# A change to a kernel

A Trainium2 kernel in Tile. Each change is traced through the code before it is run; then its result is given, and at the end why.

## The inputs

From the reference program:

~~~python
kernel_name = 'mk_conv_attn_hybrid_d2_conv_nchw128_c3f0bf'
~~~

The reference program's inputs, by name, type and shape:

~~~text
x: float32 [4, 128, 64, 64]
L0_conv_Wq: float32 [2, 4, 32, 128]
L0_conv_Wk: float32 [2, 4, 32, 128]
L0_conv_Wv: float32 [2, 4, 32, 128]
L0_conv_Wo: float32 [2, 4, 128, 32]
L0_conv_cpe_w: float32 [128, 1, 3, 3]
L0_conv_cpe_b: float32 [128]
L0_conv_ln_g: float32 [1, 128, 1, 1]
L0_conv_ln_b: float32 [1, 128, 1, 1]
L1_attn_W: float32 [384, 128]
L1_attn_b: float32 [384]
L1_ffn_W: float32 [128, 128]
L1_ffn_V: float32 [128, 128]
L1_ffn_gamma: float32 [128]
L1_ffn_beta: float32 [128]
~~~

## The kernel

This version passes the check below. Parts that the changes do not touch are left out, as marked.

~~~python
import math
from contextlib import ExitStack
import concourse.bass as bass
import concourse.tile as tile
from concourse import mybir
from concourse.masks import make_identity
from concourse._compat import with_exitstack
F32 = mybir.dt.float32
BF16 = mybir.dt.bfloat16
AF = mybir.ActivationFunctionType
ALU = mybir.AluOpType
AX = mybir.AxisListType
PSUM = bass.MemoryType.PSUM
P = 128
B, H, W = 4, 64, 64
T = H * W
WS = 16
NB = H // WS
WT = WS * WS
BR, HEADS, HD = 2, 4, 32
KR = 2
BLOCKS = ((0, 6, 0), (6, 10, 4), (10, 16, 8))
BAND = WS * W
NCH = BAND // P
BIG = 1.0e30
LAM = 0.5
SEGS = 128
SEG = T // SEGS
NH = 2 * NB
HSEGS = SEGS // NH
WARM = 11
TOL = 5e-7
TINY, HUGE = 1e-30, 1e30
QROWS = 4
NQT = WS // QROWS
QT = QROWS * WS
QKEY0 = (0, 2, 6, 8)
@with_exitstack
def conv_attn_hybrid(ctx: ExitStack, tc: tile.TileContext, ins: dict, out: bass.AP):
    nc = tc.nc
    fast = ExitStack()
    const = fast.enter_context(tc.tile_pool(name="const", bufs=1))
    dram = fast.enter_context(tc.tile_pool(name="dram", bufs=1, space=bass.MemoryType.DRAM))
    dram4 = fast.enter_context(tc.tile_pool(name="dram4", bufs=4, space=bass.MemoryType.DRAM))
    resd = [dram.tile([P, 2 * NB, BAND // 2], F32, name=f"resd{b}") for b in range(B)]
    def loaded(name, shape, dt=F32, src=None, eng=None):
        t = const.tile(shape, dt, name=name)
        (eng or nc.sync).dma_start(t, ins[name] if src is None else src)
        return t
    ident = const.tile([P, P], F32, name="ident")
    make_identity(nc, ident)
    ones = const.tile([P, P], F32, name="ones")
    nc.vector.memset(ones, 1.0)
    zeros = const.tile([P, P], BF16, name="zeros")
    nc.vector.memset(zeros, 0.0)
    causal = const.tile([P, P], F32, name="causal")
# ... lines 57 to 66 left out
    mhalf = const.tile([P, NCH], F32, name="mhalf")
    nc.vector.memset(mhalf, -0.5)
    ln_g = loaded("ln_g", [P, 1], eng=nc.scalar)
    ln_b = loaded("ln_b", [P, 1], eng=nc.scalar)
    cpe_w = loaded("cpe_w", [P, 9], eng=nc.scalar)
    cpe_b = loaded("cpe_b", [P, 1], eng=nc.scalar)
    wqT = loaded("wqT", [P, BR * P], eng=nc.scalar)
    wkT = loaded("wkT", [P, BR * P], eng=nc.scalar)
    wvT = loaded("wvT", [P, BR * P], eng=nc.scalar)
    mask_k = loaded("mask_k", [P, P], BF16, eng=nc.scalar)
    mask_q = loaded("mask_q", [P, BR * WT], BF16, eng=nc.scalar)
    pad_c = loaded("pad_c", [P, 16], eng=nc.scalar)
    woT = loaded("woT", [P, BR, P], eng=nc.scalar)
    awT = loaded("awT", [P, 3 * P], eng=nc.scalar)
    ab = loaded("ab", [P, 3], eng=nc.scalar)
    abv = loaded("abv", [P, P], src=ins["abv"].partition_broadcast(P), eng=nc.scalar)
    fwT = loaded("fwT", [P, P], eng=nc.scalar)
    fvT = loaded("fvT", [P, P], eng=nc.scalar)
    gamma = loaded("gamma", [P, 1], eng=nc.scalar)
    beta = loaded("beta", [P, 1], eng=nc.scalar)
    nc.vector.tensor_scalar(cpe_w[:, 4:5], cpe_w[:, 4:5], 1.0, None, ALU.add)
    rect = math.sqrt(1.0 + LAM * LAM * (BR - 1))
    nc.vector.tensor_scalar(woT[:, 0], woT[:, 0], 1.0 / rect, None, ALU.mult)
    nc.vector.tensor_scalar(woT[:, 1], woT[:, 1], LAM / rect, None, ALU.mult)
    ab1 = const.tile([P, 2], F32, name="ab1")
    nc.vector.tensor_scalar(ab1, ab[:, :2], 1.0, None, ALU.add)
    dmax = const.tile([P, 16], F32, name="dmax")
    nc.vector.memset(dmax, 1.0)
    dmin = const.tile([P, 16], F32, name="dmin")
    nc.vector.memset(dmin, 1.0)
    v1s = []
    for i in range(2):
        t = const.tile([P, 4, P + 1], F32, name=f"v1_{i}")
        nc.vector.memset(t, 1.0)
        v1s.append(t)
    stats = const.tile([P, B * T // 512, 6], F32, name="stats")
    wx = const.tile([P, B, NH, SEG, HSEGS], F32, name="wx")
    main = ExitStack()
    p1 = main.enter_context(tc.tile_pool(name="p1", bufs=1))
    p2 = main.enter_context(tc.tile_pool(name="p2", bufs=2))
    p3 = main.enter_context(tc.tile_pool(name="p3", bufs=3))
    px = main.enter_context(tc.tile_pool(name="px", bufs=3))
    p6 = main.enter_context(tc.tile_pool(name="p6", bufs=6))
    ps = main.enter_context(tc.tile_pool(name="ps", bufs=8, space=PSUM))
    class InOrder:
        def __init__(self, engine):
            self.engine = engine
        def __getattr__(self, name):
            op = getattr(self.engine, name)
            return lambda *a, **k: tc.keep_in_program_order(op(*a, **k))
    pe, dve, act, pool = map(InOrder, (nc.tensor, nc.vector, nc.scalar, nc.gpsimd))
    def bank():
        return ps.tile([P, 512], F32, tag="bank", name="bank")
    def run(g):
        for _ in g:
            pass
    bands = [(b, wi) for b in range(B) for wi in range(NB)]
    scale = HD ** -0.5
    def measured(pieces, eps):
        n = len(pieces)
        st = p3.tile([P, 4, 6], F32, tag="st", name="st")
        mv = p3.tile([P, 4, 2], F32, tag="mv", name="mv")
        for j, piece in enumerate(pieces):
            dve.bn_stats(st[:, j, :], piece)
        for j in range(n):
            dve.bn_aggr(mv[:, j, :], st[:, j, :])
        rs = p3.tile([P, 4], F32, tag="rs", name="rs")
        pool.tensor_scalar(rs[:, :n], mv[:, :n, 1], eps, 1.0, ALU.add, ALU.mult)
        pool.tensor_tensor(rs[:, :n], rs[:, :n], mhalf[:, :n], ALU.pow)
        return pieces, mv, rs
    def normed(found, tiles, tag):
        pieces, mv, rs = found
        xn = tiles.tile([P, 4, P], F32, tag=tag, name=tag)
        for j, piece in enumerate(pieces):
            dve.tensor_scalar(
                xn[:, j, :], piece, mv[:, j, 0:1], rs[:, j : j + 1], ALU.subtract, ALU.mult
            )
        return xn
    def turned(xn, j0, n):
        tps = bank()
        for j in range(n):
            pe.transpose(tps[:, j * P : (j + 1) * P], xn[:, j0 + j, :], ident)
        return tps
    xin = {}
    ypads = {}
    y2s = {}
    heads = {}
    def load_head(n):
        b, wi = bands[n]
        heads[n] = p1.tile([P, P], F32, tag="head", name="head")
        nc.sync.dma_start(heads[n], ins["xt"][b, wi, :, 0, :])
    def load(n):
        b, wi = bands[n]
        xin[n] = p3.tile([P, NCH, P], F32, tag="xin", name="xin")
        nc.sync.dma_start(xin[n], ins["xt"][b, wi])
    def padded(n):
        if n not in ypads:
            ypads[n] = p2.tile([P, WS + 2, W + 2], F32, tag="ypad", name="ypad")
        return ypads[n]
    def norm_rows(n):
        b, wi = bands[n]
        y = padded(n)
        below = wi < NB - 1
        first, end = (0 if wi == 0 else 1), NCH + below
        def evict(dst, src):
            act.activation(dst, src, AF.Identity, bias=ln_b, scale=ln_g)
        groups = [(0, 4), (4, 8), (8, 9)] if wi == 0 else [(1, 5), (5, end)]
        found = None
        for g in range(len(groups) + 1):
            if g:
                j0, j1 = groups[g - 1]
                xn = normed(found, p2, "xf")
            if g < len(groups):
                found = measured(
                    [xin[n][:, j, :] if j < NCH else heads.pop(n + 1) for j in range(*groups[g])],
                    1e-6,
                )
            if g:
                rows = turned(xn, 0, j1 - j0)[:, : (j1 - j0) * P]
                rows = rows.rearrange("p (r w) -> p r w", w=W)
                k1 = min(2 * j1 + 1, WS + 2)
                evict(y[:, 2 * j0 + 1 : k1, 1 : W + 1], rows[:, : k1 - 2 * j0 - 1, :])
                if j1 > NCH:
                    evict(padded(n + 1)[:, 1:3, 1 : W + 1], rows[:, 2 * (NCH - j0) :, :])
            yield
        ks = slice(1, WS + 1 + below)
        pool.tensor_copy(y[:, ks, 0:1], y[:, ks, 1:2])
        pool.tensor_copy(y[:, ks, W + 1 :], y[:, ks, W : W + 1])
        if wi == 0:
            pool.tensor_copy(y[:, 0, :], y[:, 1, :])
        if below:
            pool.tensor_copy(padded(n + 1)[:, 0, :], y[:, WS, :])
        else:
            pool.tensor_copy(y[:, WS + 1, :], y[:, WS, :])
    def taps(y2, y, c0, width):
        for tap in range(9):
            dy, dx = divmod(tap, 3)
            src = y[:, dy : dy + WS, c0 + dx : c0 + dx + width]
            if tap == 0:
                act.activation(y2, src, AF.Identity, bias=cpe_b, scale=cpe_w[:, 0:1])
            else:
                dve.scalar_tensor_tensor(
                    y2, src, cpe_w[:, tap : tap + 1], y2, ALU.mult, ALU.add
                )
            if tap % 8:
                yield
    def convolve_first():
        y = ypads.pop(0)
        for half in range(2):
            y2w = p2.tile([P, 2, WT], F32, tag="y2w", name="y2w")
            for k in range(2):
                y2 = y2w[:, k, :].rearrange("p (r c) -> p r c", c=WS)
                run(taps(y2, y, (2 * half + k) * WS, WS))
            y2s[0, half] = y2w
    def convolve(n, half):
        y = ypads[n] if half == 0 else ypads.pop(n)
        y2 = p2.tile([P, WS, 2 * WS], F32, tag="y2", name="y2")
        yield from taps(y2, y, half * 2 * WS, 2 * WS)
        y2w = p2.tile([P, 2, WT], F32, tag="y2w", name="y2w")
        act.copy(
            y2w.rearrange("p n (r c) -> p n r c", c=WS),
            y2.rearrange("p r (n c) -> p n r c", c=WS),
        )
        y2s[n, half] = y2w
    def window_inputs(w, n, wj):
        y2 = y2s[n, wj // 2][:, wj % 2, :]
        for name, wT in (("q", wqT), ("k", wkT)):
            pps = bank()
            for br in range(BR):
                pe.matmul(
                    pps[:, br * WT : (br + 1) * WT],
                    wT[:, br * P : (br + 1) * P],
                    y2,
                    start=True,
                    stop=True,
                )
            w[name] = p2.tile([P, BR * WT], F32, tag=name, name=name)
            act.copy(w[name], pps)
            yield
        vps = bank()
        v_sb = p2.tile([P, 3, BR * P], F32, tag="v_sb", name="v_sb")
        for e in range(2):
            pe.matmul(
                vps[:, e * 256 : (e + 1) * 256],
                y2[:, e * P : (e + 1) * P],
                wvT,
                start=True,
                stop=True,
            )
        act.copy(v_sb[:, 0::2, :], vps.rearrange("p (e t) -> p e t", e=2))
        nc.sync.dma_start(v_sb[:64, 1, :], v_sb[64:, 0, :])
        nc.sync.dma_start(v_sb[64:, 1, :], v_sb[:64, 2, :])
        w["v"] = v_sb
        yield
    pieces = [(br, n) for br in range(BR) for n in range(len(BLOCKS))]
    def spans(br, n):
        r0, r1, key0 = BLOCKS[n]
        return slice(br * WT + r0 * WS, br * WT + r1 * WS), br * WT + key0 * WS
    def logits(w):
        sps = [bank() for _ in range(HEADS)]
        for h in range(HEADS):
            rows = slice(h * HD, (h + 1) * HD)
            pe.matmul(sps[h], mask_k[rows], mask_q[rows], start=True, stop=False)
        for br, n in pieces:
            cols, k0 = spans(br, n)
            for h in range(HEADS):
                rows = slice(h * HD, (h + 1) * HD)
                pe.matmul(
                    sps[h][:, cols],
                    w["k"][rows, k0 : k0 + P],
                    w["q"][rows, cols],
                    start=False,
                    stop=(br, n) == pieces[-1],
                )
        for h in range(HEADS):
            es = p2.tile([P, BR * WT], F32, tag=f"es{h}", name=f"es{h}")
            act.activation(es, sps[h], AF.Exp, scale=scale)
            w["es", h] = es
    def weighted(w):
        ops, dps = bank(), bank()
        for h in range(HEADS):
            rows = slice(h * HD, (h + 1) * HD)
            pe.matmul(dps[rows], ones[:, :HD], w["es", h], start=True, stop=True)
        den = p1.tile([P, BR * WT], F32, tag="den", name="den")
        act.copy(den, dps)
        dc = p2.tile([P, 16], F32, tag="dc", name="dc")
        nc.sync.dma_start(dc, den[::HD, :])
        yield
        for br, n in pieces:
            cols, _ = spans(br, n)
            for h in range(HEADS):
                rows = slice(h * HD, (h + 1) * HD)
                c0 = br * P + h * HD
                pe.matmul(
                    ops[rows, cols],
                    w["v"][:, n, c0 : c0 + HD],
                    w["es", h][:, cols],
                    start=(br, n) == pieces[0],
                    stop=(br, n) == pieces[-1],
                )
        o_sb = p1.tile([P, BR * WT], F32, tag="o_sb", name="o_sb")
        act.copy(o_sb, ops)
        dve.tensor_tensor(dc, dc, pad_c, ALU.add)
        rc = p2.tile([P, 16], F32, tag="rc", name="rc")
        dve.reciprocal(rc, dc)
        dve.tensor_tensor(dmax, dmax, dc, ALU.max)
        dve.tensor_tensor(dmin, dmin, dc, ALU.min)
        rd = dram4.tile([HEADS, BR * WT], F32, tag="rd", name="rd")
        nc.sync.dma_start(rd.rearrange("h (a e) -> (h a) e", e=16), rc)
        rden = p1.tile([P, BR * WT], F32, tag="rden", name="rden")
        nc.sync.dma_start(rden, rd.unsqueeze(1).to_broadcast([HEADS, HD, BR * WT]))
        w["o"], w["rden"] = o_sb, rden
        yield
    oTs = {}
    def scaled(n, wj, w):
        if wj == 0:
            oTs[n] = p1.tile([P, BR, WS, W], F32, tag="oT", name="oT")
        pool.tensor_tensor(
            oTs[n][:, :, :, wj * WS : (wj + 1) * WS],
            w["o"].rearrange("p (a r c) -> p a r c", a=BR, c=WS),
            w["rden"].rearrange("p (a r c) -> p a r c", a=BR, c=WS),
            ALU.mult,
        )
    states = {}
    class Half:
        def __init__(self, n, s):
            self.n, self.s = n, s
            self.b, self.hb = bands[n][0], 2 * bands[n][1] + s
    def output0(h):
        oT = oTs[h.n].rearrange("p a r c -> p a (r c)")
        h.x = px.tile([P, 4, P], F32, tag="x1", name="x1")
        yps = bank()
        for j in range(4):
            t = slice((4 * h.s + j) * P, (4 * h.s + j + 1) * P)
            for br in range(BR):
# ... lines 342 to 347 left out
                )
        dve.tensor_tensor(
            h.x,
            yps.rearrange("p (j c) -> p j c", c=P),
# ... lines 352 to 354 left out
        if h.s == 1:
            del oTs[h.n], xin[h.n]
    def measure(h):
        h.found = measured([h.x[:, j, :] for j in range(4)], 1e-5)
    def norm(h):
        h.xn = normed(h.found, p3, "xn")
    def turn(h):
        h.xl = p2.tile([P, 512], F32, tag="xl", name="xl")
        act.copy(h.xl, turned(h.xn, 0, 4))
    def feature(h, m):
        zps = bank()
        pe.matmul(zps, awT[:, m * P : (m + 1) * P], h.xl, start=True, stop=True)
        low = p2.tile([P, 512], F32, tag="low", name="low")
        act.activation(low, zps, AF.Exp, bias=ab[:, m : m + 1])
        f = p2.tile([P, 512], F32, tag=f"f{m}", name=f"f{m}")
        dve.tensor_scalar(low, low, 1.0, None, ALU.min)
        dve.scalar_tensor_tensor(f, zps, ab1[:, m : m + 1], low, ALU.add, ALU.max)
        return f
    def queries(h):
        h.qT = feature(h, 0)
    def keys(h):
        h.kT = feature(h, 1)
    def values(h):
# ... lines 378 to 386 left out
        h.v1 = v1s[h.s]
        dve.tensor_tensor(
            h.v1[:, :, :P],
            vvps.rearrange("p (j d) -> p j d", d=P),
# ... lines 391 to 393 left out
    def turn_keys(h):
        tps = bank()
        for j in range(4):
            pe.transpose(tps[:, j * P : (j + 1) * P], h.kT[:, j * P : (j + 1) * P], ident)
        h.k1 = p2.tile([P, 512], F32, tag="k1", name="k1")
        act.copy(h.k1, tps)
    def scores(h):
        aps = bank()
        for j in range(4):
            c = slice(j * P, (j + 1) * P)
            pe.matmul(aps[:, c], h.kT[:, c], h.qT[:, c], start=True, stop=True)
        h.aT = p2.tile([P, 4, P], F32, tag="aT", name="aT")
        dve.tensor_tensor(
            h.aT,
            aps.rearrange("p (j d) -> p j d", d=P),
            causal.unsqueeze(1).to_broadcast([P, 4, P]),
            ALU.mult,
        )
    def accumulate(h):
        h.states = [states.get(h.b)]
        for e in range(2):
# ... lines 415 to 421 left out
            for d in ds:
                new = p6.tile([P, P + 1], F32, tag="state", name="state")
                if h.states[-1] is None:
                    dve.tensor_copy(new, d)
                else:
                    dve.tensor_tensor(new, h.states[-1], d, ALU.add)
                h.states.append(new)
        states[h.b] = h.states.pop()
    def attend(h, e):
        nps = bank()
# ... lines 432 to 444 left out
        rd = p3.tile([P, 2, 1], F32, tag="rd", name="rd")
        dve.tensor_scalar(rd, nv[:, :, P:], 1e-6, None, ALU.add)
        dve.reciprocal(rd, rd)
        for i in range(2):
            x = h.x[:, 2 * e + i, :]
            dve.scalar_tensor_tensor(x, nv[:, i, :P], rd[:, i, :], x, ALU.mult, ALU.add)
    def keep(h):
        rs = p1.tile([P, SEG, HSEGS], F32, tag="rs_o", name="rs_o")
        act.copy(rs, turned(h.x, 0, 4).rearrange("p (k s) -> p s k", s=SEG))
        nc.sync.dma_start(resd[h.b][:, h.hb], rs.rearrange("p s k -> p (s k)"))
    def turn_last(h):
        h.xl = p2.tile([P, 512], F32, tag="xl2", name="xl2")
        act.copy(h.xl, turned(h.xn, 0, 4))
    def product(h):
        wps = bank()
        pe.matmul(wps, fwT, h.xl, start=True, stop=True)
        act.copy(wx[:, h.b, h.hb], wps.rearrange("p (k s) -> p s k", s=SEG))
        dve.bn_stats(
            stats[:, h.b * NH + h.hb, :], wx[:, h.b, h.hb].rearrange("p s k -> p (s k)")
        )
    def layer1(n, last):
        a, c = Half(n, 0), Half(n, 1)
        y, z = last
        order = [
            (keep, z), (norm, z), None,
            (product, y), None,
            (output0, a), (measure, a), None,
            (turn_last, z), None,
            (output0, c), (norm, a), (measure, c), None,
            (turn, a), None,
            (product, z), (norm, c), None,
            (queries, a), None,
            (keys, a), None,
            (turn, c), None,
            (values, a), None,
            (queries, c), None,
            (scores, a), None,
            (keys, c), None,
            (turn_keys, a), None,
            (values, c), None,
            (accumulate, a), None,
            (turn_keys, c), None,
            (attend, a, 0), None,
            (attend, a, 1), (measure, a), None,
            (scores, c), (keep, a), (norm, a), None,
            (accumulate, c), None,
            (turn_last, a), (attend, c, 0), None,
            (attend, c, 1), (measure, c), None,
        ]
        for what in order:
            if what is None:
                yield
            elif what[1] is not None:
                what[0](*what[1:])
        halves[n] = a, c
    halves = {}
    def layer1_end(y, z):
        norm(z)
        product(y)
        yield
        keep(z)
        turn_last(z)
        yield
        product(z)
    places = [(n, wj) for n in range(len(bands)) for wj in range(NB)]
    def front(n):
        yield from norm_rows(n)
        if bands[n][1]:
            yield
        for half in range(2):
            yield from convolve(n, half)
            yield
    load(0)
    load_head(1)
    load(1)
    run(norm_rows(0))
    convolve_first()
    windows = {0: {}}
    run(window_inputs(windows[0], 0, 0))
    ahead, behind = iter(()), iter(())
    steps = {4, 7, 8, 9, *range(11, 24), 0, 1, 2}
    def between(i, gap):
        nonlocal ahead
        next(behind, None)
        if i < len(places):
            n, wj = places[i]
            if 6 * wj + gap in steps:
                next(ahead, None)
            if (wj, gap) == (0, 2):
                run(ahead)
                ahead = front(n + 1) if n + 1 < len(bands) else iter(())
    for i in range(len(places) + 2):
        if i < len(places):
            n, wj = places[i]
            if wj == 0 and n + 1 < len(bands) and bands[n + 1][1] < NB - 1:
                load_head(n + 2)
            logits(windows[i])
        if 2 <= i:
            m, wjm = places[i - 2]
            scaled(m, wjm, windows.pop(i - 2))
            if wjm == NB - 1:
                run(behind)
                behind = layer1(m, halves.pop(m - 1, (None, None)))
        between(i, 0)
        if i < len(places) and wj == 1 and n + 2 < len(bands):
            load(n + 2)
        sums = weighted(windows[i - 1]) if 1 <= i <= len(places) else iter(())
        for gap in (1, 2):
            next(sums, None)
            between(i, gap)
        run(sums)
        inputs = iter(())
        if i + 1 < len(places):
            windows[i + 1] = {}
            inputs = window_inputs(windows[i + 1], *places[i + 1])
        for gap in (3, 4, 5):
            next(inputs, None)
            between(i, gap)
        run(inputs)
    run(behind)
    run(layer1_end(*halves.pop(len(bands) - 1)))
    main.close()
    sp = fast.enter_context(tc.tile_pool(name="sp", bufs=1))
    rec = ExitStack()
    ring = rec.enter_context(tc.tile_pool(name="ring", bufs=3))
    ps_r = rec.enter_context(tc.tile_pool(name="ps_r", bufs=3, space=PSUM))
    ps_m = rec.enter_context(tc.tile_pool(name="ps_m2", bufs=2, space=PSUM))
    res = sp.tile([P, B, NH, SEG, HSEGS], F32, name="res")
# ... lines 573 to 576 left out
    mv = sp.tile([P, 2], F32, name="mv")
    nc.vector.bn_aggr(mv, stats.rearrange("p n s -> p (n s)"))
    sc = sp.tile([P, 1], F32, name="sc")
    nc.gpsimd.tensor_scalar(sc, mv[:, 1:2], 1e-5, 1.0, ALU.add, ALU.mult)
    nc.gpsimd.tensor_tensor(sc, sc, mhalf[:, :1], ALU.pow)
    nc.vector.tensor_tensor(sc, sc, gamma, ALU.mult)
    shift = sp.tile([P, 1], F32, name="shift")
    nc.vector.tensor_tensor(shift, mv[:, 0:1], sc, ALU.mult)
    nc.vector.tensor_tensor(shift, beta, shift, ALU.subtract)
    NG = 2
    GB = B // NG
    GC = GB * SEGS
    def seeded(g, s):
        bk = ps_r.tile([P, 512], F32, tag=f"bank{g}", name=f"bank{g}")
        nc.vector.tensor_scalar(
            bk[:, :GC].rearrange("p (b n k) -> p b n k", n=NH, k=HSEGS),
            wx[:, g * GB : (g + 1) * GB, :, s, :],
            sc,
            shift,
            ALU.mult,
            ALU.add,
        )
        return bk[:, :GC]
    idle = sp.tile([P, 1], F32, name="idle")
    nc.scalar.activation(idle, ones[:, :1], AF.Sigmoid)
    for g in range(NG):
        for _ in range(3):
            bk = ps_r.tile([P, 512], F32, tag=f"bank{g}", name=f"bank{g}")
# ... lines 605 to 607 left out
    warm = [sp.tile([P, GB, SEGS + 1], F32, name=f"warm{g}") for g in range(NG)]
    spare = [sp.tile([P, GB, SEGS + 1], F32, name=f"spare{g}") for g in range(NG)]
    for g in range(NG):
        nc.gpsimd.memset(warm[g][:, :, 0:1], 0.0)
    for s in range(SEG - WARM, SEG):
        for g in range(NG):
            z = seeded(g, s)
            now, was = (warm[g], spare[g]) if (SEG - 1 - s) % 2 == 0 else (spare[g], warm[g])
            if s > SEG - WARM:
                nc.tensor.matmul(
# ... lines 618 to 623 left out
    for s in range(SEG):
        ys = ring.tile([P, B * SEGS], F32, tag="ys", name="ys")
# ... lines 626 to 631 left out
        ot = ring.tile([P, B, NH, HSEGS], F32, tag="ot", name="ot")
# ... lines 633 to 636 left out
    okc = sp.tile([P, NG + 1], F32, name="okc")
    for g in range(NG):
        d = sp.tile([P, GB, SEGS], F32, tag="d", name="d", bufs=2)
# ... lines 640 to 648 left out
    okp = ps_m.tile([P, 512], F32, tag="bank", name="bank")
    nc.tensor.matmul(okp[:1, : NG + 1], ones[:, :1], okc, start=True, stop=True)
    oks = sp.tile([1, 1], F32, name="oks")
    nc.vector.tensor_reduce(oks, okp[:1, : NG + 1], AX.X, ALU.add)
    bad = sp.tile([1, 1], mybir.dt.int32, name="bad")
# ... lines 654 to 660 left out
def general(ctx: ExitStack, tc: tile.TileContext, ins: dict, out: bass.AP):
    nc = tc.nc
    const = ctx.enter_context(tc.tile_pool(name="gconst", bufs=1))
    ident = const.tile([P, P], F32, name="ident")
    make_identity(nc, ident)
    ident16 = const.tile([P, P], BF16, name="ident16")
    nc.vector.tensor_copy(ident16, ident)
    ones = const.tile([P, P], F32, name="ones")
    nc.vector.memset(ones, 1.0)
    mean_col = const.tile([P, 1], F32, name="mean_col")
    nc.vector.memset(mean_col, 1.0 / P)
    center = const.tile([P, P], F32, name="center")
    nc.vector.tensor_scalar(center, ident, -1.0 / P, None, ALU.add)
    causal = const.tile([P, P], F32, name="causal")
# ... lines 675 to 684 left out
    eps6 = const.tile([P, 1], F32, name="eps6")
    nc.vector.memset(eps6, 1e-6)
    eps5 = const.tile([P, 1], F32, name="eps5")
    nc.vector.memset(eps5, 1e-5)
    def loaded(name, shape, dt=F32, src=None, eng=None):
        t = const.tile(shape, dt, name=name)
        (eng or nc.sync).dma_start(t, ins[name] if src is None else src)
        return t
    wqT = loaded("wqT", [P, BR * P])
    wkT = loaded("wkT", [P, BR * P])
    wvT = loaded("wvT", [P, BR * P])
    ln_b = loaded("ln_b", [P, 1])
    ln_g = loaded("ln_g", [P, P], src=ins["ln_g"].rearrange("p o -> (p o)").partition_broadcast(P))
    cpe_w = loaded("cpe_w", [P, 9])
    cpe_b = loaded("cpe_b", [P, 1])
    band = const.tile([P, NQT, 4, P], BF16, name="band")
# ... lines 701 to 703 left out
    pad_top = loaded("pad_top", [P, NQT], eng=nc.scalar)
    woT = loaded("woT", [P, 2, P], src=ins["wo2T"], eng=nc.scalar)
    awT = loaded("awT", [P, 3 * P], eng=nc.scalar)
    ab = loaded("ab", [P, 3], eng=nc.scalar)
    abv = loaded("abv", [P, P], src=ins["abv"].partition_broadcast(P), eng=nc.scalar)
    fwT = loaded("fwT", [P, P], eng=nc.scalar)
    fvT = loaded("fvT", [P, P], eng=nc.scalar)
    gamma = loaded("gamma", [P, 1], eng=nc.scalar)
    beta = loaded("beta", [P, 1], eng=nc.scalar)
    nc.vector.tensor_scalar(cpe_w[:, 4:5], cpe_w[:, 4:5], 1.0, None, ALU.add)
    rect = math.sqrt(1.0 + LAM * LAM * (BR - 1))
    nc.vector.tensor_scalar(woT[0:64], woT[0:64], 1.0 / rect, None, ALU.mult)
    nc.vector.tensor_scalar(woT[64:128], woT[64:128], LAM / rect, None, ALU.mult)
    qbd = []
    for i in range(2):
        t = const.tile([P, BR, NQT, HEADS, QT], F32, name=f"qbd{i}")
        nc.gpsimd.memset(t, 0.0)
        qbd.append(t)
    res = const.tile([P, B, T], F32, name="res")
    rs3 = const.tile([P, B, T // P], F32, name="rs3")
    stats = const.tile([P, B * T // 512, 6], F32, name="stats")
    awTc = const.tile([P, 3 * P], F32, name="awTc")
    fwTc = const.tile([P, P], F32, name="fwTc")
    fwc = const.tile([P, P], F32, name="fwc")
    main = ExitStack()
    p2 = main.enter_context(tc.tile_pool(name="g_p2", bufs=2))
    p3 = main.enter_context(tc.tile_pool(name="g_p3", bufs=3))
    ps_s = main.enter_context(tc.tile_pool(name="g_ps_s", bufs=2, space=PSUM))
    ps_t = main.enter_context(tc.tile_pool(name="g_ps_t", bufs=2, space=PSUM))
    ps_m = main.enter_context(tc.tile_pool(name="g_ps_m", bufs=4, space=PSUM))
    def bank(pool=ps_m, tag="bank"):
        return pool.tile([P, 512], F32, tag=tag, name=tag)
# ... lines 736 to 743 left out
    def spread(rstd, n, rows, pool):
        diag = pool.tile([P, 512], F32, tag="diag", name="diag")
        for j in range(n):
            nc.gpsimd.tensor_scalar(
                diag[:, j * P : (j + 1) * P], ident, rstd[j], 1.0, ALU.mult, ALU.mult
            )
        bc = bank()
        nc.tensor.matmul(bc[:, : n * P], rows, diag[:, : n * P], start=True, stop=True)
        return bc
    def rstd_of(vps, rstd, n, eps):
        std = p2.tile([P, 16], F32, tag="std", name="std")
        nc.scalar.activation(std[:, :n], vps[:, :n], AF.Sqrt, bias=eps)
        nc.vector.reciprocal(rstd, std[:, :n])
    def variance(vps, at, src, n, keep=None):
        cps = bank()
        nc.tensor.matmul(cps[:, : n * P], center, src, start=True, stop=True)
        if keep is not None:
            nc.vector.tensor_copy(keep, cps[:, : n * P])
        sq = p2.tile([P, 512], F32, tag="sq", name="sq")
        nc.scalar.activation(sq[:, : n * P], cps[:, : n * P], AF.Square)
# ... lines 764 to 771 left out
    def norm_band(b, wi):
        x_t = p2.tile([P, WS + 2, W], F32, tag="x_t", name="x_t")
# ... lines 774 to 778 left out
        if hi < r1:
            nc.sync.dma_start(x_t[:, WS + 1 :, :], ins["x"][b, :, H - 1 : H, :])
        xf = x_t.rearrange("p r w -> p (r w)")
        ypad = p2.tile([P, WS + 2, W + 2], F32, tag="ypad", name="ypad")
        vps = bank()
        xc = p2.tile([P, 3, 384], F32, tag="xc", name="xc")
        for g in range(3):
            variance(vps, 3 * g, xf[:, g * 384 : (g + 1) * 384], 3, keep=xc[:, g, :])
        rstd = p2.tile([P, 16], F32, tag="rstd", name="rstd")
        rstd_of(vps, rstd[:, :9], 9, eps6)
# ... lines 789 to 803 left out
    def window_inputs(wj, ypad, qb):
        y2 = p2.tile([P, WT], F32, tag="y2", name="y2")
        y2v = y2.rearrange("p (r c) -> p r c", c=WS)
        for tap in range(9):
            dy, dx = divmod(tap, 3)
            src = ypad[:, dy : dy + WS, wj * WS + dx : wj * WS + dx + WS]
            if tap == 0:
                nc.vector.tensor_scalar(
                    y2v, src, cpe_w[:, 0:1], cpe_b, ALU.mult, ALU.add
                )
            else:
                nc.vector.scalar_tensor_tensor(
                    y2v, src, cpe_w[:, tap : tap + 1], y2v, ALU.mult, ALU.add
                )
        qps = bank()
        kps = bank()
        for br in range(BR):
            cols = slice(br * WT, (br + 1) * WT)
            nc.tensor.matmul(qps[:, cols], wqT[:, br * P : (br + 1) * P], y2, start=True, stop=True)
            nc.tensor.matmul(kps[:, cols], wkT[:, br * P : (br + 1) * P], y2, start=True, stop=True)
        for h in range(HEADS):
            rows = slice(h * HD, (h + 1) * HD)
            for br in range(BR):
                o, i = qb[rows, br, :, h, :], qps[rows, br * WT : (br + 1) * WT]
                i = i.rearrange("p (a q) -> p a q", q=QT)
                if br == 0:
                    nc.vector.tensor_copy(o, i)
                else:
                    nc.scalar.copy(o, i)
        k_sb = p2.tile([P, BR, WT], F32, tag="k_sb", name="k_sb")
        nc.scalar.copy(k_sb.rearrange("p a t -> p (a t)"), kps)
        v_sb = p2.tile([P, NQT, BR * P], F32, tag="v_sb", name="v_sb")
        for half in range(2):
            vps = bank()
            for e in range(2):
                k0 = QKEY0[2 * half + e] * WS
                nc.tensor.matmul(
                    vps[:, e * 256 : (e + 1) * 256], y2[:, k0 : k0 + P], wvT, start=True, stop=True
                )
            nc.scalar.copy(v_sb[:, 2 * half : 2 * half + 2, :].rearrange("p a t -> p (a t)"), vps)
        den = p2.tile([P, NQT, 4], F32, tag="den", name="den")
        nm = p2.tile([P, NQT, 4], F32, tag="nm", name="nm")
        return dict(qb=qb, k_sb=k_sb, v_sb=v_sb, den=den, nm=nm, attnT=[])
    def attend(w, a):
# ... lines 848 to 852 left out
        for i in range(4):
            br, pr = divmod(i, 2)
            nc.tensor.matmul(
                sps[:, i * P : (i + 1) * P],
# ... lines 857 to 862 left out
        mx = p3.tile([P, 4], F32, tag="mx", name="mx")
# ... lines 864 to 867 left out
        es = p3.tile([P, 4, P], F32, tag="es", name="es")
# ... lines 869 to 878 left out
    def turn(w, es):
        tps = bank(ps_t, "tps")
        for i in range(4):
            nc.tensor.transpose(tps[:, i * P : (i + 1) * P], es[:, i, :], ident)
        at = p3.tile([P, 4, P], F32, tag="at", name="at", bufs=5)
        nc.vector.tensor_copy(at.rearrange("p i q -> p (i q)"), tps)
        w["attnT"].append(at)
    def window_output(b, wi, wj, x_t, w):
        den, nm, v_sb, attnT = w["den"], w["nm"], w["v_sb"], w["attnT"]
        e0 = p2.tile([P, NQT, 4], F32, tag="e0", name="e0")
# ... lines 889 to 894 left out
        for half in range(2):
            aps = bank()
            for e in range(2):
                a = 2 * half + e
                for i in range(4):
                    c0 = e * 256 + i * 64
                    nc.tensor.matmul(
                        aps[:, c0 : c0 + 64],
                        attnT[a][:, i, :],
                        v_sb[:, a, i * 64 : (i + 1) * 64],
# ... lines 905 to 908 left out
            o_sb = p2.tile([P, 8, HD], F32, tag="o_sb", name="o_sb")
            for g in range(2):
                rows = slice(g * 64, (g + 1) * 64)
                r = den[rows, 2 * half : 2 * half + 2, :].rearrange("p a i -> p (a i)")
                nc.vector.tensor_tensor(
                    o_sb[rows],
# ... lines 915 to 918 left out
            for e in range(2):
                a = 2 * half + e
                nc.tensor.transpose(
                    oTps[:, a * P : (a + 1) * P],
# ... lines 923 to 925 left out
        oT = p2.tile([P, 2, NQT, QT], F32, tag="oT", name="oT")
        nc.scalar.copy(oT, oTps.rearrange("p (a g q) -> p g a q", g=2, q=QT))
        yps = bank()
        for g in range(2):
            nc.tensor.matmul(
                yps[:, :WT],
                woT[:, g, :],
                oT[:, g].rearrange("p a q -> p (a q)"),
                start=g == 0,
                stop=g == 1,
            )
        cols = slice(wj * WS, (wj + 1) * WS)
        nc.vector.tensor_tensor(
            res[:, b, wi * BAND : (wi + 1) * BAND].rearrange("p (r c) -> p r c", c=W)[:, :, cols],
            yps[:, :WT].rearrange("p (r c) -> p r c", c=WS),
            x_t[:, 1 : WS + 1, cols],
            ALU.add,
        )
    running = {}
    def linear_attention(b, wi):
# ... lines 946 to 950 left out
        rstd = p2.tile([P, 16], F32, tag="rstd", name="rstd")
        rstd_of(vps, rstd[:, :8], 8, eps5)
        yield
        for s in range(2):
            t0 = wi * BAND + s * 512
            tok = res[:, b, t0 : t0 + 512]
            bc = spread([rstd[:, 4 * s + j : 4 * s + j + 1] for j in range(4)], 4, ones, p2)
            xl = p2.tile([P, 512], F32, tag="xl", name="xl")
            nc.vector.tensor_tensor(xl, tok, bc, ALU.mult)
            qk = []
            for m in range(2):
                zps = bank()
                nc.tensor.matmul(zps, awTc[:, m * P : (m + 1) * P], xl, start=True, stop=True)
                low = p2.tile([P, 512], F32, tag="low", name="low")
                nc.vector.tensor_scalar(low, zps, ab[:, m : m + 1], 0.0, ALU.add, ALU.min)
                f = p2.tile([P, 512], F32, tag=f"f{m}", name=f"f{m}")
# ... lines 967 to 969 left out
                qk.append(f)
            yield
            qT, kT = qk
            v1 = p2.tile([P, 4, P + 1], F32, tag="v1", name="v1")
# ... lines 974 to 988 left out
            )
            yield
            ktps = bank(ps_t, "tps")
            for j in range(4):
                nc.tensor.transpose(ktps[:, j * P : (j + 1) * P], kT[:, j * P : (j + 1) * P], ident)
            k1 = p2.tile([P, 512], F32, tag="k1", name="k1")
# ... lines 995 to 999 left out
            aT = p2.tile([P, 4, P], F32, tag="aT", name="aT")
# ... lines 1001 to 1005 left out
            )
            yield
            yps = bank(ps_t, "tps")
            for j in range(4):
# ... lines 1010 to 1018 left out
                new = p2.tile([P, P + 1], F32, tag="state", name="state")
                if state is None:
                    nc.vector.tensor_copy(new, dps[:, : P + 1])
                else:
                    nc.vector.tensor_tensor(new, state, dps[:, : P + 1], ALU.add)
                state = new
                rd = p3.tile([P, 1], F32, tag="rd", name="rd")
                nc.vector.tensor_scalar(rd, nps[:, P : P + 1], 1e-6, None, ALU.add)
                nc.vector.reciprocal(rd, rd)
                yt = p2.tile([P, P], F32, tag="yt", name="yt")
                nc.vector.tensor_scalar(yt, nps[:, :P], rd, None, ALU.mult)
                nc.tensor.transpose(yps[:, c], yt, ident)
            nc.vector.tensor_tensor(tok, tok, yps, ALU.add)
            yield
        running[b] = state
        vps = bank()
# ... lines 1035 to 1037 left out
        rstd_of(vps, rs3[:, b, 8 * wi : 8 * wi + 8], 8, eps5)
        yield
        for s in range(2):
            t0 = wi * BAND + s * 512
            j0 = 8 * wi + 4 * s
            bc = spread([rs3[:, b, j0 + j : j0 + j + 1] for j in range(4)], 4, ones, p2)
            xl = p2.tile([P, 512], F32, tag="xl", name="xl")
            nc.vector.tensor_tensor(xl, res[:, b, t0 : t0 + 512], bc, ALU.mult)
            wps = bank()
            nc.tensor.matmul(wps, fwTc, xl, start=True, stop=True)
            nc.vector.bn_stats(stats[:, (b * T + t0) // 512, :], wps)
            yield
    bands = [(b, wi) for b in range(B) for wi in range(H // WS)]
    places = [(n, wj) for n in range(len(bands)) for wj in range(W // WS)]
    normed = {0: norm_band(*bands[0])}
    windows = {0: window_inputs(0, normed[0][1], qbd[0])}
    behind = iter(())
    late = None
    for g in range(NQT * len(places) + 1):
        i, a = divmod(g, NQT)
        done = late and (*late, windows[late[0]]["es"])
        if i < len(places):
            attend(windows[i], a)
            late = (i, a)
        if done:
            di, da, es = done
            turn(windows[di], es)
            if da == NQT - 1:
                n, wj = places[di]
                window_output(*bands[n], wj, normed[n][0], windows.pop(di))
                if wj == W // WS - 1:
                    for _ in behind:
                        pass
                    behind = linear_attention(*bands[n])
        if i < len(places):
            n, wj = places[i]
            if a == 1 and wj == 1 and n + 1 < len(bands):
                normed[n + 1] = norm_band(*bands[n + 1])
            if a == 1 and i + 1 < len(places):
                m, wjm = places[i + 1]
                windows[i + 1] = window_inputs(wjm, normed[m][1], qbd[(i + 1) % 2])
            next(behind, None)
    for _ in behind:
        pass
    main.close()
    sp = ctx.enter_context(tc.tile_pool(name="g_sp", bufs=2))
    ps_r = ctx.enter_context(tc.tile_pool(name="g_ps_r", bufs=2, space=PSUM))
    ps_m = ctx.enter_context(tc.tile_pool(name="ps_m2", bufs=2, space=PSUM))
    mv = sp.tile([P, 2], F32, name="mv")
    nc.vector.bn_aggr(mv, stats.rearrange("p n s -> p (n s)"))
    sc = sp.tile([P, 1], F32, name="sc")
    nc.scalar.activation(sc, mv[:, 1:2], AF.Sqrt, bias=eps5)
    nc.vector.reciprocal(sc, sc)
    nc.vector.tensor_tensor(sc, sc, gamma, ALU.mult)
    shift = const.tile([P, 1], F32, name="shift")
    nc.vector.tensor_tensor(shift, mv[:, 0:1], sc, ALU.mult)
    nc.vector.tensor_tensor(shift, beta, shift, ALU.subtract)
    nc.vector.tensor_scalar(fwc, fwc, sc, None, ALU.mult)
    wps = ps_m.tile([P, 512], F32, tag="bank", name="bank")
    nc.tensor.transpose(wps[:, :P], fwc, ident)
    fws = const.tile([P, P], F32, name="fws")
    nc.vector.tensor_copy(fws, wps[:, :P])
    NB = T // P
    def inputs_of(tb):
        diag = sp.tile([P, 512], F32, tag="diag", name="diag")
# ... lines 1103 to 1111 left out
        bc = ps_m.tile([P, 512], F32, tag="bank", name="bank")
        nc.tensor.matmul(bc, ones, diag, start=True, stop=True)
        xl = sp.tile([P, P, B], F32, tag="xl", name="xl")
# ... lines 1115 to 1121 left out
        rps = ps_r.tile([P, P, B], F32, tag="rps", name="rps")
# ... lines 1123 to 1133 left out
    for tb in range(NB):
        rps = nxt
        if tb + 1 < NB:
            nxt = inputs_of(tb + 1)
        ys = sp.tile([P, P, B], F32, tag="ys", name="ys", bufs=3)
# ... lines 1139 to 1145 left out
        ot = sp.tile([P, B, SEG, P // SEG], F32, tag="ot", name="ot")
# ... lines 1147 to 1172 left out
def _masks():
    import numpy as np
    keys = np.zeros((HEADS, HD, P), np.float32)
    for k in range(P):
        keys[:, k // WS, k] = 1.0
        keys[:, 8 + k % WS, k] = 1.0
    queries = np.zeros((HEADS, HD, BR, WT), np.float32)
    pad = np.zeros((1, BR, WT), np.float32)
    for r0, r1, key0 in BLOCKS:
        for q in range(r0 * WS, r1 * WS):
            r, c = divmod(q, WS)
            for i in range(8):
                queries[:, i, :, q] = 0.0 if abs(key0 + i - r) <= KR else -BIG
            for j in range(WS):
                queries[:, 8 + j, :, q] = 0.0 if abs(j - c) <= KR else -BIG
# ... lines 1188 to 1190 left out
    return keys.reshape(P, P), queries.reshape(P, BR * WT), np.tile(pad.reshape(HD, 16), (HEADS, 1))
def kernel(**inputs):
# ... lines 1193 to 1196 left out
    def get(name):
        return np.asarray(inputs[name])
# ... lines 1199 to 1231 left out
    for name, a in arrays.items():
        a = np.ascontiguousarray(a)
        sent[f"in_{name}"] = a
        ins[name] = nc.dram_tensor(
            f"in_{name}", a.shape, mybir.dt.from_np(a.dtype), kind="ExternalInput"
        ).ap()
    out = nc.dram_tensor("out_0", (SEG, P, B, SEGS), F32, kind="ExternalOutput").ap()
# ... lines 1239 to 1243 left out
~~~

## The check

Each version is built for the chip and then run in the instruction-level simulator with its race detector on. The run must end, and the outputs must be finite and agree with the reference within bounds. A version can fail by a data race, a semaphore race, a deadlock, NaN or inf, wrong values, a read of memory that it has not written, or a refusal by the build. The simulator fills memory that was never written with NaN and refuses most reads of bytes that still belong to an earlier tile. Tile gives a tile its slot at its first write; tiles of one tag take their slots in the order in which the code first writes them, while other ready work may be reordered; a deadlock over slots is found when the kernel is built.

## Change 1, to the kernel above

~~~diff
--- before.py
+++ after.py
@@ -124,13 +124,13 @@
     scale = HD ** -0.5
     def measured(pieces, eps):
         n = len(pieces)
-        st = p3.tile([P, 4, 6], F32, tag="st", name="st")
-        mv = p3.tile([P, 4, 2], F32, tag="mv", name="mv")
+        st = p6.tile([P, 4, 6], F32, tag="st", name="st")
+        mv = p6.tile([P, 4, 2], F32, tag="mv", name="mv")
         for j, piece in enumerate(pieces):
             dve.bn_stats(st[:, j, :], piece)
         for j in range(n):
             dve.bn_aggr(mv[:, j, :], st[:, j, :])
-        rs = p3.tile([P, 4], F32, tag="rs", name="rs")
+        rs = p6.tile([P, 4], F32, tag="rs", name="rs")
         pool.tensor_scalar(rs[:, :n], mv[:, :n, 1], eps, 1.0, ALU.add, ALU.mult)
         pool.tensor_tensor(rs[:, :n], rs[:, :n], mhalf[:, :n], ALU.pow)
         return pieces, mv, rs
@@ -173,15 +173,15 @@
         groups = [(0, 4), (4, 8), (8, 9)] if wi == 0 else [(1, 5), (5, end)]
         found = None
         for g in range(len(groups) + 1):
-            if g:
-                j0, j1 = groups[g - 1]
-                xn = normed(found, p2, "xf")
+            before = found
             if g < len(groups):
                 found = measured(
                     [xin[n][:, j, :] if j < NCH else heads.pop(n + 1) for j in range(*groups[g])],
                     1e-6,
                 )
             if g:
+                j0, j1 = groups[g - 1]
+                xn = normed(before, p2, "xf")
                 rows = turned(xn, 0, j1 - j0)[:, : (j1 - j0) * P]
                 rows = rows.rearrange("p (r w) -> p r w", w=W)
                 k1 = min(2 * j1 + 1, WS + 2)
@@ -198,30 +198,26 @@
             pool.tensor_copy(padded(n + 1)[:, 0, :], y[:, WS, :])
         else:
             pool.tensor_copy(y[:, WS + 1, :], y[:, WS, :])
-    def taps(y2, y, c0, width):
+    def taps(y2, y, c0, width, each):
         for tap in range(9):
             dy, dx = divmod(tap, 3)
             src = y[:, dy : dy + WS, c0 + dx : c0 + dx + width]
             if tap == 0:
                 act.activation(y2, src, AF.Identity, bias=cpe_b, scale=cpe_w[:, 0:1])
             else:
-                dve.scalar_tensor_tensor(
-                    y2, src, cpe_w[:, tap : tap + 1], y2, ALU.mult, ALU.add
-                )
-            if tap % 8:
+                dve.scalar_tensor_tensor(y2, src, cpe_w[:, tap : tap + 1], y2, ALU.mult, ALU.add)
+            if tap % each == 0:
                 yield
-    def convolve_first():
-        y = ypads.pop(0)
-        for half in range(2):
-            y2w = p2.tile([P, 2, WT], F32, tag="y2w", name="y2w")
-            for k in range(2):
-                y2 = y2w[:, k, :].rearrange("p (r c) -> p r c", c=WS)
-                run(taps(y2, y, (2 * half + k) * WS, WS))
-            y2s[0, half] = y2w
+    def convolve_first(wj):
+        half, k = divmod(wj, 2)
+        if k == 0:
+            y2s[0, half] = p2.tile([P, 2, WT], F32, tag="y2w", name="y2w")
+        y2 = y2s[0, half][:, k, :].rearrange("p (r c) -> p r c", c=WS)
+        run(taps(y2, ypads.pop(0) if wj == NB - 1 else ypads[0], wj * WS, WS, 8))
     def convolve(n, half):
         y = ypads[n] if half == 0 else ypads.pop(n)
         y2 = p2.tile([P, WS, 2 * WS], F32, tag="y2", name="y2")
-        yield from taps(y2, y, half * 2 * WS, 2 * WS)
+        yield from taps(y2, y, half * 2 * WS, 2 * WS, 1 + half)
         y2w = p2.tile([P, 2, WT], F32, tag="y2w", name="y2w")
         act.copy(
             y2w.rearrange("p n (r c) -> p n r c", c=WS),
@@ -306,6 +302,7 @@
                 )
         o_sb = p1.tile([P, BR * WT], F32, tag="o_sb", name="o_sb")
         act.copy(o_sb, ops)
+        yield
         dve.tensor_tensor(dc, dc, pad_c, ALU.add)
         rc = p2.tile([P, 16], F32, tag="rc", name="rc")
         dve.reciprocal(rc, dc)
@@ -466,8 +463,8 @@
         a, c = Half(n, 0), Half(n, 1)
         y, z = last
         order = [
-            (keep, z), (norm, z), None,
-            (product, y), None,
+            (keep, z), None,
+            (norm, z), (product, y), None,
             (output0, a), (measure, a), None,
             (turn_last, z), None,
             (output0, c), (norm, a), (measure, c), None,
@@ -486,10 +483,10 @@
             (turn_keys, c), None,
             (attend, a, 0), None,
             (attend, a, 1), (measure, a), None,
-            (scores, c), (keep, a), (norm, a), None,
-            (accumulate, c), None,
-            (turn_last, a), (attend, c, 0), None,
-            (attend, c, 1), (measure, c), None,
+            (scores, c), (keep, a), None,
+            (accumulate, c), (norm, a), None,
+            (attend, c, 0), None,
+            (turn_last, a), (attend, c, 1), (measure, c), None,
         ]
         for what in order:
             if what is None:
@@ -507,32 +504,26 @@
         yield
         product(z)
     places = [(n, wj) for n in range(len(bands)) for wj in range(NB)]
-    def front(n):
-        yield from norm_rows(n)
-        if bands[n][1]:
-            yield
-        for half in range(2):
-            yield from convolve(n, half)
-            yield
+    def front():
+        for n in range(1, len(bands)):
+            yield from norm_rows(n)
+            if bands[n][1]:
+                yield
+            for half in range(2):
+                yield from convolve(n, half)
+                yield
     load(0)
     load_head(1)
     load(1)
     run(norm_rows(0))
-    convolve_first()
+    convolve_first(0)
     windows = {0: {}}
     run(window_inputs(windows[0], 0, 0))
-    ahead, behind = iter(()), iter(())
-    steps = {4, 7, 8, 9, *range(11, 24), 0, 1, 2}
+    ahead, behind = front(), iter(())
     def between(i, gap):
-        nonlocal ahead
+        if i < len(places) and (i % NB or gap in (0, 5)) and (i or gap):
+            next(ahead, None)
         next(behind, None)
-        if i < len(places):
-            n, wj = places[i]
-            if 6 * wj + gap in steps:
-                next(ahead, None)
-            if (wj, gap) == (0, 2):
-                run(ahead)
-                ahead = front(n + 1) if n + 1 < len(bands) else iter(())
     for i in range(len(places) + 2):
         if i < len(places):
             n, wj = places[i]
@@ -541,11 +532,12 @@
             logits(windows[i])
         if 2 <= i:
             m, wjm = places[i - 2]
-            scaled(m, wjm, windows.pop(i - 2))
             if wjm == NB - 1:
                 run(behind)
                 behind = layer1(m, halves.pop(m - 1, (None, None)))
         between(i, 0)
+        if 2 <= i:
+            scaled(m, wjm, windows.pop(i - 2))
         if i < len(places) and wj == 1 and n + 2 < len(bands):
             load(n + 2)
         sums = weighted(windows[i - 1]) if 1 <= i <= len(places) else iter(())
@@ -553,6 +545,8 @@
             next(sums, None)
             between(i, gap)
         run(sums)
+        if i == 0:
+            convolve_first(1)
         inputs = iter(())
         if i + 1 < len(places):
             windows[i + 1] = {}
@@ -561,6 +555,9 @@
             next(inputs, None)
             between(i, gap)
         run(inputs)
+        if i == 0:
+            convolve_first(2)
+            convolve_first(3)
     run(behind)
     run(layer1_end(*halves.pop(len(bands) - 1)))
     main.close()
~~~

### Trace

1. The hunks in order.
- `measured`: tags `st`, `mv`, `rs` go from `p3` (3 slots) to `p6` (6 slots).
- `norm_rows`: `measured` of group g is traced before `normed(before, ...)` of group g-1.
- `taps` gets `each`, the tap spacing of its yields. `convolve_first(wj)` does one window per call. `convolve` passes `1 + half`.
- `weighted`: a yield follows `act.copy(o_sb, ops)`.
- `layer1`: `norm(z)` moves to step 2, `norm(a)` to step 22, `turn_last(a)` to step 24.
- `front()` becomes one generator over bands 1 to 15. `between` has a new condition and calls `ahead` first.
- `scaled` moves behind `between(i, 0)`. `convolve_first(1)` precedes window 1's inputs. Windows 2 and 3 come at the end of trip 0.

2. Space, in padded bytes. The visible constants are 81216, of which `wx` is 65536. `p1` is 16896, `p2` is 2 x 40736 = 81472, `p3` without the moved tags is 18528, and `px` is 6144. `p6` holds `state` at 6 x 544 = 3264 plus 6 x (96 + 32 + 32) = 960. The sum is 208480 against about 212,800, which leaves about 4,300. The change adds 480. Lines 57 to 66 are left out, so the total is only the visible one, and it shows no overflow. PSUM keeps its 8 banks.

3. Does `norm_rows` normalise with the right statistics? `before = found` is taken before `found` is replaced. At g=0 it is None and unused. At g=1 `before` holds group 0's pieces, `mv` and `rs`, and `j0, j1 = groups[g - 1]` matches them. In the last trip no new measurement is made and `before` is the last group. The `heads.pop(n + 1)` tile is kept alive inside `pieces`, so `normed` still reads it. The pairing holds.

4. Can the six statistic slots close a cycle? In `layer1`, `measure(a)` at step 3 is used at step 5, and `measure(c)` at 5 is used at 7. The later `measure(a)` at 20 is used at 22, and `measure(c)` at 24 is used at step 2 of the next band. Each front call adds at most one measurement. A front result can wait over gaps 1 to 4 of a trip with i % 4 = 0. `layer1` is then at steps 19 to 24 and measures at most twice. Fewer than six tiles lie between a measurement and its use, so no later first write precedes the read it needs.

5. Front calls against the yields. `norm_rows` at wi=0 yields 4 times; at wi>0 it yields 3 and `front` adds one. Half 0 has 9 tap yields plus one, and half 1 has taps 0, 2, 4, 6, 8 plus one. The total is 4 + 10 + 6 = 20. Four trips of `between` give 2 + 18 = 20 calls, but trip 0 gives one, since gap 0 is excluded.
- Band 1: call 1 at i=0 gap 5, calls 2-7 at i=1, 8-13 at i=2, and call 14 at i=3 gap 0, which sets `y2s[1, 0]`. The inputs of place 4 read it at i=3 gap 3. Call 20 at i=4 gap 0 sets `y2s[1, 1]`, and place 6 reads it at i=5.
- A middle band n+1 has its 14th call at i=4n+3 gap 0 and its 20th at i=4n+4 gap 0, one trip ahead of its reader.
- Band 15 ends at i=60 gap 0, and place 62 reads at i=61. Later calls use the default of `next`.
Every dictionary entry exists before it is used.

6. Are the inputs of the earlier front loaded? Band n+1 starts at i=4n gap 5. `xin[n + 1]` was loaded at i=4(n-1)+1, or before the loop for band 1. `heads[n + 2]` comes at the top of i=4n, before its measurement at i=4n+1 at the earliest. At n=3, band 4 is a first band, so the guard `0 < 3` loads head 5. With one `head` slot, the previous head's last read is traced at i=4(n-1)+1 or slightly later in that trip. It precedes the new write.

7. `ypad` has two slots. Could band 2's pad evict band 0's while windows 2 and 3 still need it? `padded(2)` is first written in `norm_rows(1)` at i=1. `convolve_first(3)` takes `ypads.pop(0)` at the end of i=0, and call 1 at i=0 gap 5 only measures. For later bands the generator finishes `convolve(n-1, 1)` before it enters `norm_rows(n)`. All readers come first.

8. `y2w` has two slots. `y2s[0, 0]` half 0 is written by `convolve_first(0)` before place 0, and half 1 by `convolve_first(1)` before place 1's inputs. `y2s[0, 1]` is written at the end of i=0 for places 2 and 3, at i=1 and i=2. `y2s[1, 0]` at i=3 reuses a slot last read at i=0. `y2s[2, 0]` at i=7 follows the inputs of place 5 at i=4. No unwritten half is read.

9. `weighted` with the extra yield: gap 1 reaches the first yield, gap 2 reaches the new one, and `run(sums)` after `between(i, 2)` executes `dc`, `rc`, `rd`, `rden` and `w["o"], w["rden"] = o_sb, rden`. `scaled` for that place is in trip i+1, so both keys exist. `ops` is read by `act.copy` before the yield, so no bank is held across it.

10. `scaled` after `between(i, 0)`: the new `o_sb` is written at gap 2 and the new `rden` after it, so the one-slot tiles are read first. When wjm=3, `between(i, 0)` runs only `keep(z)`. `output0(a)` is step 3, at gap 2, and `scaled` precedes it. `output0(c)` is step 5, at gap 4 of i=4n+5. The next `oT` is first written at i=4n+6. The single slot is free by then. At i=65 the last `scaled` precedes `run(behind)`'s `output0`.

11. `layer1` still has 24 steps for 24 gaps. Delayed `norm(z)` reads `z.x` at step 2; `x1` tile 2n+1 reuses tile 2n-2, whose last read is step 22 of the band before. `norm(a)` at 22 reads `a.x` after `attend(a, 1)` at 20, and `turn_last(a)` at 24 reads the resulting `xn`. `xn` has three slots, and its order z, a, c, a stays short-lived. `xl2` of a is written at 24 and read by `product(y)` at step 2; z's is written at step 4 and read at 7. In `layer1_end`, `y.xl` comes from step 24. The values are unchanged.

12. Do the banks close a cycle with the in-order engines? In the visible bodies each `bank()` is evacuated before its step yields, and the largest group is four in `logits`. The inner lines of `attend`, `accumulate`, `values` and `output0` are left out and unchanged. PE, DVE, ACT and Pool follow the traced order, and each wait points backwards in it. The slot wait of `load(n + 2)` on `output0(c)` of band n-1 blocks nothing that this reader needs. No new operand puts Pool on PSUM, which the Trainium skill's "PSUM — Partial Sum Buffer" page forbids.

13. No fault was found. The riskiest access is the read of `y2s[n + 1, 1]` at i=4n+5. It is closed by the 20-call count, which puts its write at i=4n+4 gap 0. The second riskiest is the `oT` read after the moved `scaled`, closed by `output0` being step 3. The remaining doubt is the about 4,300 bytes of visible spare space and the lines left out. The forecast is that the version passes.

Verdict before the run: it passes the check (chance of passing: 90 in 100).

### Result

The version passed the check. It also gave the right result on a Trainium2 chip.

## Why change 1 passed

A near version deadlocked:

~~~text
DeadlockException: Deadlock detected!
Tile xin_907 (needed by I-908, InstDMACopy from kernel.py::161) is waiting for a slot of tag 'xin' (without tag= or offset=, a tile's tag is its name) of pool 'p3' (bufs=3); all of that tag's slots are held by xin_149, xin_153, xin_394.
Tile head_2130 (needed by I-2131, InstDMACopy from kernel.py::157) is waiting for a slot of tag 'head' (without tag= or offset=, a tile's tag is its name) of pool 'p1' (bufs=1); all of that tag's slots are held by head_722.
[cut]
~~~

From that version to this one:

~~~diff
--- before.py
+++ after.py
@@ -546,6 +546,6 @@
             between(i, gap)
         run(sums)
-        if i < NB - 1:
-            convolve_first(i + 1)
+        if i == 0:
+            convolve_first(1)
         inputs = iter(())
         if i + 1 < len(places):
@@ -556,4 +556,7 @@
             between(i, gap)
         run(inputs)
+        if i == 0:
+            convolve_first(2)
+            convolve_first(3)
     run(behind)
     run(layer1_end(*halves.pop(len(bands) - 1)))
~~~

The easiest place to break is `ypad`, a `p2` tag with two slots. Bands 0 and 1 hold both. `front()` reaches `evict(padded(n + 1)[:, 1:3, 1 : W + 1], ...)` for band 2 in its third call, at i=1 gap 1, and that first write needs band 0's slot.

The lines `convolve_first(2)` and `convolve_first(3)` under `if i == 0:` trace the last reads of band 0's pad at the end of trip 0, before that write; windows 0 and 1 are convolved earlier still. The wait for that slot then points backwards.

The near version's `convolve_first(i + 1)` traces windows 2 and 3 at i=1 and i=2, after gap 1. Their tap 0 is an `act.activation`, while the evict is also on `act`, which `keep_in_program_order` holds in order. The evict waits for pad reads that stand behind it on its own engine.

The message prints `xin` and `head` waits and is cut. These are likely the loads backed up behind that stop, and the `ypad` entry is not printed. The deciding rule comes from the code together with the stated slot rule: a slot goes at first write, in traced order.

The trace in hindsight. The forecast was right. Step 7 decided it: `padded(2)` is written at i=1, after `convolve_first(3)` at the end of i=0.

Step 4, "A front result can wait over gaps 1 to 4 of a trip with i % 4 = 0": by step 5's own count each band's first front call is at i=4n gap 5 and the next ones follow at i=4n+1, so no front measurement waits over those gaps. The conclusion of step 4 still holds.

Step 10, "`between(i, 0)` runs only `keep(z)`": at i=4n+5 the remainder by `NB` is 1, so `front` is advanced first while bands remain. Also in step 10, "`scaled` precedes `run(behind)`'s `output0`": `next(behind, None)` is unconditional, so at i=65 both `output0` calls run at gaps 2 and 4, before `run(behind)`. The order against `scaled` still holds.

Step 12 rested on left-out lines and on a guess that the `load(n + 2)` slot wait blocks nothing; that load is traced before the `output0(c)` it waits for. The pass settles this for the build, and step 2's left-out constants too. Its 208480 bytes recount correctly.

To carry over. When calls that read a multi-slot tile are moved between loop trips, find the trip and gap where the next tile of that tag is first written, and, where writer and reader share an engine held in program order, check that every read of the oldest tile is traced earlier.
